# A change to a kernel

A Trainium2 kernel in raw Bass. Each change is traced through the code before it is run; then its result is given, and at the end why.

## The inputs

From the reference program:

~~~python
kernel_name = 'mk_adaln_d1_jaxref_r4_82917f'
_drawn_inputs = setup_inputs
def setup_inputs(seed: int=0):
    np.random.seed(seed)
    _w = jnp.asarray
    def _L0_attn_setup():
        import jax, jax.numpy as jnp
        import numpy as np
        B, S, DIN, DIM = (1, 1024, 256, 256)
        NH, NKV = (16, 4)
        HD = DIM // NH
        GS = NH // NKV
        key = jax.random.key(seed)
        ks = jax.random.split(key, 5)
        def w(k, shape, fan_in):
            return jax.random.normal(k, shape, jnp.float32) * fan_in ** (-0.5)
        return {'x': jax.random.normal(ks[0], (B, S, DIN), jnp.float32), 'wq': w(ks[1], (DIM, DIN), DIN), 'wk': w(ks[2], (NKV * HD, DIN), DIN), 'wv': w(ks[3], (NKV * HD, DIN), DIN), 'wo': w(ks[4], (DIM, DIM), DIM)}
    _L0_attn_in = _L0_attn_setup()
    def _L0_ffn_setup():
        import jax, jax.numpy as jnp
        import numpy as np
        HIDDEN = 256
        INTER = 1024
        key = jax.random.key(seed)
        k1, k2, k3, k4, k5 = jax.random.split(key, 5)
        hidden_states = jax.random.normal(k1, (4, 512, HIDDEN), dtype=jnp.float32)
        W1 = jax.random.normal(k2, (HIDDEN, INTER), dtype=jnp.float32) * (1.0 / np.sqrt(HIDDEN))
        b1 = jax.random.normal(k3, (INTER,), dtype=jnp.float32) * 0.02
        W2 = jax.random.normal(k4, (INTER, HIDDEN), dtype=jnp.float32) * (1.0 / np.sqrt(INTER))
        b2 = jax.random.normal(k5, (HIDDEN,), dtype=jnp.float32) * 0.02
        return {'hidden_states': hidden_states, 'W1': W1, 'b1': b1, 'W2': W2, 'b2': b2}
    _L0_ffn_in = _L0_ffn_setup()
    _L0_c = _w((lambda *s: np.random.randn(*s).astype(np.float32) * 0.05)(2, 256))
    _L0_wmod = _w((lambda *s: np.random.randn(*s).astype(np.float32) * 0.05)(256, 6 * 256) * 256 ** (-0.5))
    _d = {'L0_attn_x': _L0_attn_in['x'], 'L0_attn_wq': _L0_attn_in['wq'], 'L0_attn_wk': _L0_attn_in['wk'], 'L0_attn_wv': _L0_attn_in['wv'], 'L0_attn_wo': _L0_attn_in['wo'], 'L0_ffn_W1': _L0_ffn_in['W1'], 'L0_ffn_b1': _L0_ffn_in['b1'], 'L0_ffn_W2': _L0_ffn_in['W2'], 'L0_ffn_b2': _L0_ffn_in['b2'], 'L0_c': _L0_c, 'L0_wmod': _L0_wmod}
    _x0 = _d['L0_attn_x']
    _d['L0_attn_x'] = jax.random.normal(jax.random.fold_in(jax.random.key(seed), 1), (2, 2048, 256), dtype=_x0.dtype)
    del _x0
    return _d
def setup_inputs(seed=0):
    import zlib
    import numpy as np
    out = dict(_drawn_inputs(seed))
    spreads = {}
    factors = {'L0_ffn_b1': 8.0, 'L0_ffn_b2': 8.0}
    for name, (base, spread) in spreads.items():
        noise = np.random.default_rng([zlib.crc32(name.encode()), seed]).standard_normal(out[name].shape)
        drawn = base * np.exp(spread * noise) if base else spread * noise
        out[name] = jnp.asarray(drawn.astype(out[name].dtype))
    for name, factor in factors.items():
        out[name] = (out[name] * factor).astype(out[name].dtype)
    return out
~~~

## The kernel

This version passes the check below. Parts that the changes do not touch are left out, as marked.

~~~python
from contextlib import ExitStack
import numpy as np
import concourse.bass as bass
from concourse import mybir
F32 = mybir.dt.float32
F32R = mybir.dt.float32r
BF16 = mybir.dt.bfloat16
ACT = mybir.ActivationFunctionType
ALU = mybir.AluOpType
AX_X = mybir.AxisListType.X
B, S, D = 2, 2048, 256
HEADS, GROUPS, HD = 16, 4, 16
GH = HEADS // GROUPS
INTER = 1024
EPS = 1e-5
SCALE = float(HD) ** -0.5
P = 128
CHUNK = 512
CT = CHUNK // P
CHUNKS = S // CHUNK
TILES = S // P
DH = D // P
MT = INTER // P
HALF_HEADS = HEADS // DH
Q_PARTS = (0, 0, 0, 1, 1, 2)
K_PARTS = (0, 1, 2, 0, 1, 0)
ROWS = len(Q_PARTS) * HD
SHIFT_ROWS = ROWS + 2
VW = 32
RING = 3
BEGUN = 1
DMA = 16
NEG = -3.0e38
BANKS = 8
MISC = 7
SCORE_BANKS = (0, 1, 2)
MAX_BANKS = (3, 4, 5)
OUT_BANK = 6
SPLIT = ()
PIECES = {"q": DH, "kv": DH, "wo": 2, "up": DH, "down": MT}
LEAD = 2.4
SCALES = 6
PROBS = 3
VALUES = 1.95
XN = 1
def columns(c, j):
    return CHUNK - max(0, j - CT * c) * P
def te_time(step):
    if step[0] == "scores":
        return columns(step[1], step[3])
    if step[0] == "values":
        return 4 * columns(step[1], step[3]) + 100
    if step[0] == "fill":
        return (3 if step[1] in SPLIT else 4) * CHUNK if step[1] in PIECES else 2 * CHUNK
    return 0
def ve_time(step):
    _, c, _, _, i, k = step
    return CHUNK + 64 if k < c else (i + 1) * P + 64
def make_plan():
    def fill(what, c, count):
        return [("fill", what, c, n, p) for n in range(count) for p in range(PIECES.get(what, 1))]
    def maxima(c, g):
        return [("max", c, g, m, i, k) for m in range(GH) for i in range(CT) for k in range(c + 1)]
    def project(c):
        steps = fill("kv", c, 1) + fill("q", c, 1) + [("middle", "kv", c, 0)]
        return steps + fill("q", c, DH)[DH:] + [("middle", "q", c, 0)] + fill("v", c, 1) + [("middle", "q", c, 1)]
    def stats(kind, c):
        return [(kind, c, i) for i in range(CT)]
# ... lines 69 to 73 left out
    def spread(steps, begin, end):
        for n, step in enumerate(steps):
            placed.append((begin + (n + 0.5) * (end - begin) / len(steps), len(placed), step))
# ... lines 77 to 113 left out
    middle, begin = [], 0
# ... lines 115 to 119 left out
        load = sum(ve_time(s) for s in steps)
# ... lines 121 to 128 left out
        begin = stop
    middle += [s for _, _, s in base[begin:]]
    for n in range(SCALES):
        placed_scale = 1 + 2.3 * n
        spot = next(k for k, s in enumerate(middle) if s[0] == "scores" and unit_of[s[1:4]] >= placed_scale)
        middle.insert(spot, ("scale", n))
    middle = [("load", CHUNKS - 1), ("shifts", 1)] + middle
    end = CHUNKS - 1
    maxima_0 = maxima(0, 0)
    loads = [("load", c) for c in range(CHUNKS - 1)]
    rows = [("negmax", 0, 0), ("maxrows", 0, 0)]
    intro = loads + stats("ln1", 0) + fill("mod", 0, 1) + [("shifts", 0)] + stats("xn1", 0) + fill("xT", 0, DH)
    intro += project(0) + fill("gate", 0, B) + [("split_up",)] + maxima_0 + rows
    turn = {}
    for ahead_too in (True, False):
        def ahead(steps):
            return steps if ahead_too else []
        up, down = fill("up", end, MT), fill("down", end, CT // 2)
        steps = ahead(loads + stats("ln1", 0) + [("shifts", 0)]) + [("fill", "oT", *rounds[-1], 0)]
# ... lines 148 to 150 left out
        for n, piece in enumerate(up):
# ... lines 152 to 155 left out
    return intro, middle + turn[True], middle + turn[False]
def ends(step):
    return step[0] == "fill" and step[4] == PIECES.get(step[1], 1) - 1
class Tally:
    def __init__(self, sections, count, base=0, chosen=None):
        self.base, self.upto, total = base, [], []
        for sec, steps in enumerate(sections):
            upto, sum_ = {}, 0
            for step in steps:
                sum_ += count(step) if count else step in chosen[sec]
                upto[step] = sum_
            self.upto.append(upto)
            total.append(sum_)
        self.intro, self.body = total[0], total[1]
    def value(self, sec, b, k):
        if sec == INTRO:
            return self.base + k
        return b * self.body + (self.intro + self.base + k)
    def before(self, sec, b):
        return self.value(sec, b, 0)
    def at(self, sec, b, step, plus=0):
        return self.value(sec, b, self.upto[sec][step] + plus)
INTRO, BODY, LAST = range(3)
def banks(sections):
    found, ring = [], (MISC,) + SCORE_BANKS
    for steps in sections:
        units = [n for n, s in enumerate(steps) if s[0] == "values"]
        here, turn = {}, 0
        for n, step in enumerate(steps):
            if step[0] == "fill" and step[:4] not in here:
                beside = units and n < units[-1]
                here[step[:4]] = MISC if beside else ring[turn % len(ring)]
                turn += not beside
        found.append(here)
    return found
def adaln_block(nc, x, w_q, w_kv, w_o, w_up, b_up, w_down, b_down, cond, w_mod, out):
# ... lines 192 to 196 left out
    def steps(kind, *rest):
        return lambda s: s[:1 + len(rest)] == (kind, *rest)
    def tally(select, by=1, base=0):
        return Tally(sections, lambda s: by if select(s) else 0, base)
    def last_tile(s, *kinds):
        return s[0] in kinds and s[2] == CT - 1
    def splits(s):
        return ends(s) and s[1] in ("q", "kv")
    def column(s):
        return s[3] if s[1] == "q" else DH
    fills = tally(ends, base=BEGUN)
# ... lines 208 to 223 left out
    xns = tally(lambda s: last_tile(s, "xn1", "xn2"))
    projections = tally(splits)
    stacks = [tally(lambda s, n=n: splits(s) and column(s) == n, DMA * len(Q_PARTS), DMA) for n in range(DH + 1)]
    vTs = tally(lambda s: ends(s) and s[1] == "kv")
    oTs = tally(lambda s: ends(s) and s[1] == "oT")
    biases = tally(lambda s: last_tile(s, "xn2"))
    scaled = tally(steps("scale"))
    shifted = [tally(steps("shifts", n)) for n in range(2)]
    with ExitStack() as ctx:
        def sb(name, shape, dt=F32):
            return ctx.enter_context(nc.sbuf_tensor(name, shape, dt))
        def sem(name):
            return ctx.enter_context(nc.semaphore(name))
        psum = ctx.enter_context(nc.psum_tensor("psum", [P, BANKS, CHUNK], F32))
        wq = sb("wq", [P, DH, D])
        wkv = sb("wkv", [P, DH, P])
        wo = sb("wo", [P, DH, D])
        wup = sb("wup", [P, DH, INTER])
        wdown = sb("wdown", [P, MT, D])
        wmod = sb("wmod", [P, DH, 6 * D])
        bup = sb("bup", [P, MT])
        bdown = sb("bdown", [P, D])
        wo_g = sb("wo_g", [P, DH, D])
        wdown_g = sb("wdown_g", [P, MT, D])
        bdown_g = sb("bdown_g", [P, D])
        cnd = sb("cnd", [P, DH, B])
        cnd_e = sb("cnd_e", [P, DH, B])
        cnd_r = sb("cnd_r", [P, DH, B])
# ... lines 252 to 254 left out
        shifts = sb("shifts", [P, 2, 2 * DH])
        gate = sb("gate", [P, B, 2 * D])
# ... lines 257 to 264 left out
        var_eps = sb("var_eps", [P, CT])
        neg_mean = sb("neg_mean", [P, CT])
        rstd = sb("rstd", [P, CT])
        shift = sb("shift", [P, CT])
        xn = sb("xn", [P, CT, D])
        hT = sb("hT", [P, DH, CHUNK])
        part = [sb(f"part{n}", [P, DH + 1, CHUNK], BF16) for n in range(3)]
        rest = sb("rest", [P, DH + 1, CHUNK])
        vT = sb("vT", [GROUPS * HD, CHUNK])
        q_stack = sb("q_stack", [P, 2, HEADS, CHUNK], BF16)
        k_stack = sb("k_stack", [P, GROUPS, S], BF16)
        values = sb("values", [P, TILES, GROUPS, VW])
        scratch = sb("scratch", [P, RING, CHUNK], BF16)
# ... lines 278 to 281 left out
        probs = sb("probs", [P, PROBS, GH, CHUNK])
        o_sb = sb("o_sb", [P, CHUNK])
        inv_sum = sb("inv_sum", [P, CT, GH])
        ctx_tok = sb("ctx_tok", [P, CT, GROUPS, GH * HD])
        ctxT = sb("ctxT", [P, DH, CHUNK])
        relu = sb("relu", [P, MT, CHUNK])
        gate_pos, gate_abs = relu[:, 0, :], relu[:, 1, :]
        s_cond = sem("cond_loaded")
        s_small = sem("biases_loaded")
        s_wmod = sem("wmod_loaded")
        s_wq = sem("wq_loaded")
        s_wffn = sem("wo_wffn_loaded")
        s_x = [sem(f"x_loaded{c}") for c in range(CHUNKS)]
        s_stack = [sem(f"stack_loaded{n}") for n in range(DH + 1)]
        s_negrow = sem("neg_rows_in_stack")
        s_out = [sem(f"out_stored{c}") for c in range(CHUNKS)]
        s_fill = sem("fill_ready")
        s_drained = [sem(f"bank_drained{n}") for n in range(BANKS)]
# ... lines 300 to 315 left out
        s_gate = sem("gate_steps")
        s_scaled = sem("weights_scaled")
        s_ln = sem("ln_steps")
        s_var = sem("var_ready")
        s_rstd = sem("rstd_ready")
        s_xn = sem("xn_ready")
        s_bias = sem("down_bias_added")
        s_hi = sem("high_part_ready")
        s_mid = sem("mid_part_ready")
        s_lo = sem("low_part_ready")
        s_vT = sem("vT_ready")
        s_apart = sem("waits_standing_alone")
        s_inv = sem("inv_sum_ready")
        def unit_columns(c, j):
            return max(0, j - CT * c) * P
        def slices(m, n=P):
            return slice(m * n, (m + 1) * n)
        def fill_end(what, c, n):
            return ("fill", what, c, n, PIECES.get(what, 1) - 1)
        def shape_oT(bank):
            return psum[:, bank, :].rearrange("p (i m v) -> p i m v", i=CT, m=GH)
        def batch_of(sec, b, step):
            ahead = step[0] == "shifts" and step[1] == 0 or step[0] == "ln1" and step[1] == 0 \
                or step[0] == "load" and step[1] < CHUNKS - 1
            return b + 1 if sec == BODY and ahead else b
        def ring_wait(eng, semaphore, tally, sec, b, n):
            eng.wait_ge(semaphore, tally.value(sec, b, max(n + 1, RING)))
        def wait_drained(eng, sec, b, what, c, n):
            bank = bank_in[sec][("fill", what, c, n)]
            eng.wait_ge(s_drained[bank], drains[bank].at(sec, b, fill_end(what, c, n)))
        def wait_filled(eng, sec, b, step):
            eng.wait_ge(s_fill, fills.at(sec, b, step))
        def wait_apart(eng, semaphore, value):
            eng.wait_ge(semaphore, value)
            eng.sem_inc(s_apart, 1)
        block = ctx.enter_context(nc.Block())
        @block.sync
        def _(sp):
            for s in s_out + s_stack + [s_negrow]:
                sp.sem_inc(s, DMA)
            for s in s_drained + [s_fill, s_o]:
                sp.sem_inc(s, BEGUN)
            def emit(sec, b):
                for step in sections[sec]:
                    kind = step[0]
                    if kind == "load":
                        c, of = step[1], batch_of(sec, b, step)
                        sp.wait_ge(s_out[c], 2 * DMA * of + DMA)
                        sp.dma_start(xs[:, c], x[bass.ds(of, 1), slices(c, CHUNK), :]
                                     .rearrange("a (t p) d -> p (a t) d", p=P)).then_inc(s_x[c], DMA)
                    elif splits(step):
                        _, what, c, _, _ = step
                        n = column(step)
                        parts = Q_PARTS if n < DH else K_PARTS
                        for p, written in enumerate((s_hi, s_mid, s_lo)):
                            sp.wait_ge(written, projections.at(sec, b, step))
                            for r in (r for r, q in enumerate(parts) if q == p):
                                if n < DH:
                                    sp.dma_start(q_stack[slices(r, HD), c % 2, slices(n, HALF_HEADS), :],
                                                 part[p][:, n, :]).then_inc(s_stack[n], DMA)
                                else:
                                    sp.dma_start(k_stack[slices(r, HD), :, slices(c, CHUNK)],
                                                 part[p][P // 2:P, n, :]).then_inc(s_stack[n], DMA)
                    elif kind == "maxrows":
                        _, c, g = step
                        sp.wait_ge(s_max_free, frees.at(sec, b, step))
                        sp.dma_start(q_stack[ROWS:SHIFT_ROWS, c % 2, slices(g, GH), :],
                                     neg_rows[:]).then_inc(s_negrow, DMA)
                    elif ends(step) and step[1] == "down":
                        _, _, c, n, _ = step
                        wait_drained(sp, sec, b, "down", c, n)
                        sp.dma_start(out[bass.ds(b, 1), slices(2 * c + n, CHUNK // 2), :]
                                     .rearrange("a (t p) d -> p (a t) d", p=P),
                                     xs[:, c, slices(n, 2), :]).then_inc(s_out[c], DMA)
            emit(INTRO, 0)
            with sp.Fori(0, B - 1) as b:
                emit(BODY, b)
            emit(LAST, B - 1)
            for c in range(CHUNKS):
                sp.wait_ge(s_out[c], 2 * DMA * B + DMA)
        @block.gpsimd
        def _(pool):
# ... lines 398 to 417 left out
            pool.wait_ge(s_silu, 1)
            nc.gpsimd.tensor_copy(silu_rep[:], silu[:].unsqueeze(3).to_broadcast([P, DH, B, P])).then_inc(s_rep, 1)
            def emit(sec, b):
                for step in sections[sec]:
                    kind = step[0]
                    if last_tile(step, "ln1", "ln2"):
                        pool.wait_ge(s_var, norms.at(sec, b, step))
                        nc.gpsimd.tensor_tensor(rstd[:], var_eps[:], mhalf[:], ALU.pow).then_inc(s_rstd, 1)
                        pool.wait_ge(s_rstd, rstds.at(sec, b, step, -1))
                        nc.gpsimd.tensor_tensor(shift[:], neg_mean[:], rstd[:], ALU.mult).then_inc(s_rstd, 1)
                    elif last_tile(step, "xn2"):
                        c = step[1]
                        pool.wait_ge(s_xn, xns.at(sec, b, step))
                        if c == 0:
                            pool.wait_ge(s_scaled, scaled.at(sec, b, ("scale", 1)))
                        nc.gpsimd.tensor_tensor(xs[:, c], xs[:, c],
                                                bdown_g[:].unsqueeze(1).to_broadcast([P, CT, D]),
                                                ALU.add).then_inc(s_bias, 1)
                    elif kind == "scale":
                        n = step[1]
                        if n == 0:
                            pool.wait_ge(s_gate, 5 * B)
                            pool.wait_ge(s_wffn, 3 * DMA)
                            pool.wait_ge(s_small, 2 * DMA)
                            wait_apart(pool, s_fill, fills.before(sec, b))
                        ga, gb = (gate[:, bass.ds(b, 1), slices(k, D)] for k in range(2))
                        if n == 0:
                            nc.gpsimd.tensor_tensor(wo_g[:], wo[:], ga.to_broadcast([P, DH, D]),
                                                    ALU.mult).then_inc(s_scaled, 1)
                        elif n == 1:
                            nc.gpsimd.tensor_tensor(bdown_g[:].unsqueeze(1), bdown[:].unsqueeze(1), gb,
                                                    ALU.mult).then_inc(s_scaled, 1)
                        else:
                            k = slices(n - 2, MT // (SCALES - 2))
                            nc.gpsimd.tensor_tensor(wdown_g[:, k, :], wdown[:, k, :],
                                                    gb.to_broadcast([P, MT // (SCALES - 2), D]),
                                                    ALU.mult).then_inc(s_scaled, 1)
                    elif splits(step):
                        n = column(step)
                        pool.wait_ge(s_mid, projections.at(sec, b, step))
                        nc.gpsimd.tensor_tensor(part[2][:, n, :], rest[:, n, :], part[1][:, n, :],
                                                ALU.subtract).then_inc(s_lo, 1)
                    elif kind == "scores" and step[1:4] in diagonal and step[4] % 2:
                        _, c, g, j, h = step
                        u, first = unit_no[(c, g, j)], unit_columns(c, j)
                        wait_apart(pool, s_exp, exps.at(sec, b, step))
                        p = probs[:, u % PROBS, h - 1:h + 1, first:first + P]
                        nc.gpsimd.affine_select(out=p, in_=p, compare_op=ALU.is_ge, fill=0.0, base=0,
                                                pattern=[[0, 2], [1, P]],
                                                channel_multiplier=-1).then_inc(s_masked, 1)
            emit(INTRO, 0)
            with pool.Fori(0, B - 1) as b:
                emit(BODY, b)
            emit(LAST, B - 1)
        @block.scalar
        def _(act):
            for k in range(DH):
                act.dma_start(cnd[:, k, :], cond[slices(k), :]).then_inc(s_cond, DMA)
            act.dma_start(wmod[:], w_mod.rearrange("(k p) n -> p k n", p=P)).then_inc(s_wmod, DMA)
            for w, src, done in ((wq, w_q, s_wq), (wkv, w_kv, s_wq), (wo, w_o, s_wffn),
                                 (wup, w_up, s_wffn), (wdown, w_down, s_wffn)):
                act.dma_start(w[:], src.rearrange("(k p) n -> p k n", p=P)).then_inc(done, DMA)
            act.dma_start(bup[:], b_up).then_inc(s_small, DMA)
            act.dma_start(bdown[:], b_down.partition_broadcast(P)).then_inc(s_small, DMA)
            act.sem_inc(s_exp, RING)
            act.wait_ge(s_cond, DH * DMA)
            nc.scalar.activation(cnd_e[:], cnd[:], ACT.Exp, scale=-1.0).then_inc(s_cexp, 1)
            def split_high(sec, b, step, n):
                act.wait_ge(s_stack[n], stacks[n].at(sec, b, step, -DMA * len(Q_PARTS)))
                wait_filled(act, sec, b, step)
                bank = bank_in[sec][step[:4]]
                nc.scalar.activation(part[0][:, n, :], psum[:, bank, :], ACT.Copy).then_inc(s_hi, 1)
            def emit(sec, b):
                for step in sections[sec]:
                    kind = step[0]
                    if kind == "scores":
                        _, c, g, j, h = step
                        u, first = unit_no[(c, g, j)], unit_columns(c, j)
                        n = u * GH + h
                        act.wait_ge(s_scores, scores.at(sec, b, step))
                        nc.scalar.activation(probs[:, u % PROBS, h, first:], psum[:, SCORE_BANKS[n % RING], first:],
                                             ACT.Exp, scale=SCALE).then_inc(s_exp, 1)
                    elif kind in ("xn1", "xn2"):
                        _, c, i = step
                        if i == 0:
                            act.wait_ge(s_rstd, rstds.at(sec, b, ("ln" + kind[2], c, CT - 1)))
                            act.wait_ge(s_fill, fills.at(sec, b, step))
                        last = nc.scalar.activation(xn[:, i, :], xs[:, c, i, :], ACT.Identity,
                                                    scale=rstd[:, i:i + 1], bias=shift[:, i:i + 1])
                        if i == CT - 1:
                            last.then_inc(s_xn, 1)
                    elif kind == "values" and step[3] == CT * (step[1] + 1) - 1:
                        act.wait_ge(s_pv, rounds.at(sec, b, step))
                        nc.scalar.activation(o_sb[:], psum[:, OUT_BANK, :], ACT.Copy).then_inc(s_o, 1)
                    elif kind == "middle":
                        _, what, c, n = step
                        wait_drained(act, sec, b, what, c, n)
                        n = n if what == "q" else DH
                        nc.scalar.activation(part[1][:, n, :], rest[:, n, :], ACT.Copy).then_inc(s_mid, 1)
                    if not ends(step):
                        continue
                    _, what, c, n, _ = step
                    bank = bank_in[sec][step[:4]]
                    src, done = psum[:, bank, :], s_drained[bank]
                    if what in ("xT", "hT"):
                        norm = ("xT", "hT").index(what)
                        if c == 0:
                            act.wait_ge(s_shifts[norm], shifted[norm].at(sec, b, ("shifts", norm)))
                        wait_filled(act, sec, b, step)
                        nc.scalar.activation(hT[:, n, :], src, ACT.Identity, scale=shifts[:, norm, DH + n:DH + n + 1],
                                             bias=shifts[:, norm, n:n + 1]).then_inc(done, 1)
                    elif what == "q":
                        split_high(sec, b, step, n)
                    elif what == "kv":
                        wait_filled(act, sec, b, step)
                        nc.scalar.activation(vT[:], psum[0:P // 2, bank, :], ACT.Copy).then_inc(s_vT, 1)
                        split_high(sec, b, step, DH)
                    elif what == "ctxT":
                        wait_filled(act, sec, b, step)
                        nc.scalar.activation(ctxT[:, n, :], src, ACT.Copy).then_inc(done, 1)
                    elif what == "up":
                        wait_filled(act, sec, b, step)
                        nc.scalar.activation(relu[:, n, :], src, ACT.Relu, bias=bup[:, n:n + 1]).then_inc(done, 1)
            emit(INTRO, 0)
            with act.Fori(0, B - 1) as b:
# ... lines 543 to 545 left out
        def _(dve):
            dve.sem_inc(s_max_free, RING)
            pair_of_ones = float(np.array([0x3F803F80], np.uint32).view(np.float32)[0])
            nc.vector.memset(k_stack[ROWS:SHIFT_ROWS, :, :].bitcast(F32), pair_of_ones).then_inc(s_const, 1)
            def emit(sec, b):
                for step in sections[sec]:
# ... lines 552 to 576 left out
                    elif kind == "maxrows":
                        _, c, g = step
                        n = maxes.upto[sec][step] - 1
                        dve.wait_ge(s_negrow, negrows.at(sec, b, step, -DMA))
                        dve.wait_ge(s_max_ready, maxes.at(sec, b, step))
                        nc.vector.tensor_copy(neg_rows[:], psum[:].bitcast(BF16)[0:2 * GH * CT, MAX_BANKS[n % RING], 0:P])\
                            .then_inc(s_max_free, 1)
                    elif kind in ("ln1", "ln2"):
                        _, c, i = step
                        if kind == "ln1":
                            dve.wait_ge(s_x[c], DMA * batch_of(sec, b, step) + DMA)
                        else:
                            wait_drained(dve, sec, b, "wo", c, i // 2)
                        last = nc.vector.bn_stats(stats[:, i, :], xs[:, c, i, :])
                        if i == CT - 1:
                            last.then_inc(s_ln, 1)
                            wait_apart(dve, s_ln, lns.at(sec, b, step, -2))
                            for t in range(CT):
                                last = nc.vector.bn_aggr(mv[:, t, :], stats[:, t, :])
                            last.then_inc(s_ln, 1)
                            dve.wait_ge(s_ln, lns.at(sec, b, step, -1))
                            nc.vector.tensor_scalar(neg_mean[:], mv[:, :, 0], -1.0, None, ALU.mult).then_inc(s_ln, 1)
                            nc.vector.tensor_scalar(var_eps[:], mv[:, :, 1], EPS, None, ALU.add).then_inc(s_var, 1)
                    elif kind == "shifts":
                        norm = step[1]
                        if sec == INTRO:
                            dve.wait_ge(s_mod, 2)
                        elif norm == 0:
                            wait_drained(dve, sec, b, "xT", CHUNKS - 1, DH - 1)
                        else:
                            bank = bank_in[BODY][("fill", "hT", CHUNKS - 1, DH - 1)]
                            dve.wait_ge(s_drained[bank], drains[bank].before(sec, b))
                        dve.sem_inc(s_apart, 1)
                        nc.vector.tensor_copy(shifts[:, norm, :].unsqueeze(2),
# ... lines 611 to 641 left out
                    elif splits(step):
                        n = column(step)
                        dve.wait_ge(s_hi, projections.at(sec, b, step))
                        nc.vector.tensor_tensor(rest[:, n, :], psum[:, bank, :], part[0][:, n, :],
                                                ALU.subtract).then_inc(done, 1)
                    elif what == "v":
                        wait_filled(dve, sec, b, step)
                        nc.vector.tensor_copy(values[:, slices(c, CT), :, 0:HD],
                                              psum[:, bank, 0:CT * GROUPS * HD]
                                              .rearrange("p (t g d) -> p t g d", t=CT, g=GROUPS)).then_inc(done, 1)
                    elif what == "oT":
                        o = shape_oT(bank)
                        wait_filled(dve, sec, b, step)
                        nc.vector.reciprocal(inv_sum[:], o[:, :, :, HD]).then_inc(s_inv, 1)
                        dve.wait_ge(s_inv, oTs.at(sec, b, step))
                        nc.vector.tensor_tensor(ctx_tok[:, :, n, :].rearrange("p i (m d) -> p i m d", m=GH),
                                                o[:, :, :, 0:HD],
                                                inv_sum[:].unsqueeze(3).to_broadcast([P, CT, GH, HD]),
                                                ALU.mult).then_inc(done, 1)
                    elif what in ("wo", "down"):
                        if what == "down":
                            dve.wait_ge(s_bias, biases.at(sec, b, ("xn2", c, CT - 1)))
                        wait_filled(dve, sec, b, step)
                        to = xs[:, c, slices(n, 2), :]
                        nc.vector.tensor_tensor(to, psum[:, bank, :].rearrange("p (t d) -> p t d", t=2), to,
                                                ALU.add).then_inc(done, 1)
            emit(INTRO, 0)
            with dve.Fori(0, B - 1) as b:
                emit(BODY, b)
            emit(LAST, B - 1)
        @block.tensor
        def _(pe):
            pe.wait_ge(s_const, 7)
            pe.wait_ge(s_wmod, DMA)
            def emit(sec, b):
                for step in sections[sec]:
                    kind = step[0]
                    if kind == "scores":
                        _, c, g, j, h = step
                        first = unit_columns(c, j)
                        n = scores.upto[sec][step] - 1
                        if n == 0:
                            for bank in SCORE_BANKS:
                                pe.wait_ge(s_drained[bank], drains[bank].before(sec, b))
                        if j == 0 and h == 0:
                            pe.wait_ge(s_negrow, negrows.before(sec, b) if c == g == 0
                                       else negrows.at(sec, b, ("maxrows", c, g)))
                        ring_wait(pe, s_exp, scores, sec, b, n)
                        nc.tensor.matmul(psum[:, SCORE_BANKS[n % RING], first:], k_stack[0:SHIFT_ROWS, g, slices(j)],
                                         q_stack[0:SHIFT_ROWS, c % 2, GH * g + h, first:],
                                         start=True, stop=True).then_inc(s_scores, 1)
                    elif kind == "values":
                        _, c, g, j = step
                        u, first = unit_no[(c, g, j)], unit_columns(c, j)
                        if j == 0:
                            pe.wait_ge(s_o, outs.value(sec, b, GROUPS * c + g))
                        if j == 0 and c > 0:
                            wait_drained(pe, sec, b, "v", c, 0)
# ... lines 700 to 738 left out
                    if piece == 0:
                        pe.wait_ge(s_drained[bank], drains[bank].at(sec, b, fill_end(what, c, n), -1))
                    if what == "mod":
                        pe.wait_ge(s_silu, 1)
                        for col, (which, half) in enumerate((w, h) for w in (0, 1, 3, 4) for h in range(DH)):
                            for k in range(DH):
                                last = nc.tensor.matmul(to[:, slices(col, B)], wmod[:, k, slices(which * DH + half)],
                                                        silu[:, k, :], start=(k == 0), stop=(k == DH - 1))
                    elif what == "gate":
                        pe.wait_ge(s_rep, 1)
                        for col, which in enumerate((2, 5)):
                            for k in range(DH):
# ... lines 751 to 753 left out
                    elif what in ("xT", "hT"):
                        pe.wait_ge(s_xn, xns.at(sec, b, ("xn1" if what == "xT" else "xn2", c, CT - 1)))
                        for i in range(CT):
                            last = nc.tensor.transpose(to[:, slices(i)], xn[:, i, slices(n)], ident[:])
                    elif what in ("q", "kv"):
                        if what == "kv":
                            wait_drained(pe, sec, b, "xT", c, piece)
                        if what == "kv" and sec == INTRO:
                            pe.wait_ge(s_wq, 2 * DMA)
                        w = wq[:, piece, slices(n)] if what == "q" else wkv[:, piece, :]
                        last = nc.tensor.matmul(to, w, hT[:, piece, :], start=(piece == 0), stop=(piece == DH - 1))
                    elif what == "v":
                        wait_apart(pe, s_vT, vTs.at(sec, b, fill_end("kv", c, 0)))
                        for i in range(CT):
                            last = nc.tensor.transpose(to[:, slices(i, GROUPS * HD)], vT[:, slices(i)],
                                                       ident[0:GROUPS * HD, 0:GROUPS * HD])
                    elif what == "oT":
                        pe.wait_ge(s_o, outs.value(sec, b, GROUPS * c + n + 1))
                        for i in range(CT):
                            last = nc.tensor.transpose(to[:, slices(i)], o_sb[:, slices(i)], ident[:])
                    elif what == "ctxT":
                        wait_drained(pe, sec, b, "oT", c, GROUPS - 1)
                        for i in range(CT):
                            last = nc.tensor.transpose(to[:, slices(i)],
                                                       ctx_tok[:, i].rearrange("p g d -> p (g d)")[:, slices(n)],
                                                       ident[:])
                    elif what == "wo":
                        if c == 0 and n == 0 and piece == 0:
                            pe.wait_ge(s_scaled, scaled.at(sec, b, ("scale", 0)))
                        for k in range(DH):
                            if n == 0 and piece == 0:
                                wait_drained(pe, sec, b, "ctxT", c, k)
                            last = nc.tensor.matmul(to[:, slices(piece, D)], ctxT[:, k, slices(2 * n + piece)],
                                                    wo_g[:, k, :], start=(k == 0), stop=(k == DH - 1))
                    elif what == "up":
                        if n == 0:
                            wait_drained(pe, sec, b, "hT", c, piece)
                        last = nc.tensor.matmul(to, wup[:, piece, slices(n)], hT[:, piece, :],
                                                start=(piece == 0), stop=(piece == DH - 1))
                    elif what == "down":
                        if c == 0 and n == 0 and piece == 0:
                            pe.wait_ge(s_scaled, scaled.at(sec, b, ("scale", SCALES - 1)))
                        i, quarter = divmod(piece, MT // 2)
                        for k in range(2 * quarter, 2 * quarter + 2):
                            if n == i == 0:
                                wait_drained(pe, sec, b, "up", c, k)
                            last = nc.tensor.matmul(to[:, slices(i, D)], relu[:, k, slices(2 * n + i)],
                                                    wdown_g[:, k, :], start=(k == 0), stop=(k == MT - 1))
                    if ends(step):
                        last.then_inc(s_fill, 1)
            emit(INTRO, 0)
            with pe.Fori(0, B - 1) as b:
                emit(BODY, b)
            emit(LAST, B - 1)
def kernel(L0_attn_x, L0_attn_wq, L0_attn_wk, L0_attn_wv, L0_attn_wo, L0_ffn_W1, L0_ffn_b1, L0_ffn_W2, L0_ffn_b2,
# ... lines 809 to 811 left out
    def by_channel(w, heads):
        return w.reshape(heads, HD, D).transpose(1, 0, 2).reshape(heads * HD, D)
    wq = np.asarray(L0_attn_wq).reshape(DH, HALF_HEADS * HD, D)
    w_q = np.concatenate([by_channel(w, HALF_HEADS) for w in wq], 0).T
    w_kv = np.concatenate([np.asarray(L0_attn_wv), by_channel(np.asarray(L0_attn_wk), GROUPS)], 0).T
# ... lines 817 to 824 left out
    args = [nc.dram_tensor(name, a.shape, mybir.dt.from_np(a.dtype), kind="ExternalInput").ap()
            for name, a in arrays.items()]
    out = nc.dram_tensor("out", (B, S, D), F32, kind="ExternalOutput").ap()
# ... lines 828 to 831 left out
~~~

## The check

Each version is built for the chip and then run in the instruction-level simulator with its race detector on. The run must end, and the outputs must be finite and agree with the reference within bounds. A version can fail by a data race, a semaphore race, a deadlock, NaN or inf, wrong values, a read of memory that it has not written, or a refusal by the build. The simulator fills memory that was never written with NaN and refuses most reads of bytes that still belong to an earlier tile.

## Change 1, to the kernel above

~~~diff
--- before.py
+++ after.py
@@ -36,7 +36,7 @@
 SCORE_BANKS = (0, 1, 2)
 MAX_BANKS = (3, 4, 5)
 OUT_BANK = 6
-SPLIT = ()
+SPLIT = ("q", "kv", "up")
 PIECES = {"q": DH, "kv": DH, "wo": 2, "up": DH, "down": MT}
 LEAD = 2.4
 SCALES = 6
@@ -132,13 +132,13 @@
         placed_scale = 1 + 2.3 * n
         spot = next(k for k, s in enumerate(middle) if s[0] == "scores" and unit_of[s[1:4]] >= placed_scale)
         middle.insert(spot, ("scale", n))
-    middle = [("load", CHUNKS - 1), ("shifts", 1)] + middle
+    middle = [("load", CHUNKS - 1), ("load_back",), ("shifts", 1)] + middle
     end = CHUNKS - 1
     maxima_0 = maxima(0, 0)
     loads = [("load", c) for c in range(CHUNKS - 1)]
     rows = [("negmax", 0, 0), ("maxrows", 0, 0)]
     intro = loads + stats("ln1", 0) + fill("mod", 0, 1) + [("shifts", 0)] + stats("xn1", 0) + fill("xT", 0, DH)
-    intro += project(0) + fill("gate", 0, B) + [("split_up",)] + maxima_0 + rows
+    intro += [("split", "qkv")] + project(0) + fill("gate", 0, B) + [("split", "up")] + maxima_0 + rows
     turn = {}
     for ahead_too in (True, False):
         def ahead(steps):
@@ -227,6 +227,7 @@
     vTs = tally(lambda s: ends(s) and s[1] == "kv")
     oTs = tally(lambda s: ends(s) and s[1] == "oT")
     biases = tally(lambda s: last_tile(s, "xn2"))
+    hs = tally(lambda s: ends(s) and s[1] in ("xT", "hT"))
     scaled = tally(steps("scale"))
     shifted = [tally(steps("shifts", n)) for n in range(2)]
     with ExitStack() as ctx:
@@ -235,14 +236,10 @@
         def sem(name):
             return ctx.enter_context(nc.semaphore(name))
         psum = ctx.enter_context(nc.psum_tensor("psum", [P, BANKS, CHUNK], F32))
-        wq = sb("wq", [P, DH, D])
-        wkv = sb("wkv", [P, DH, P])
-        wo = sb("wo", [P, DH, D])
-        wup = sb("wup", [P, DH, INTER])
-        wdown = sb("wdown", [P, MT, D])
-        wmod = sb("wmod", [P, DH, 6 * D])
+        wq = [sb(f"wq{n}", [P, DH, D], F32R) for n in range(2)]
+        wkv = [sb(f"wkv{n}", [P, DH, P], F32R) for n in range(2)]
+        wup = [sb(f"wup{n}", [P, DH, INTER], F32R) for n in range(2)]
         bup = sb("bup", [P, MT])
-        bdown = sb("bdown", [P, D])
         wo_g = sb("wo_g", [P, DH, D])
         wdown_g = sb("wdown_g", [P, MT, D])
         bdown_g = sb("bdown_g", [P, D])
@@ -268,6 +265,7 @@
         shift = sb("shift", [P, CT])
         xn = sb("xn", [P, CT, D])
         hT = sb("hT", [P, DH, CHUNK])
+        h_parts = [sb(f"h_part{n}", [P, DH, CHUNK], F32R) for n in range(2)]
         part = [sb(f"part{n}", [P, DH + 1, CHUNK], BF16) for n in range(3)]
         rest = sb("rest", [P, DH + 1, CHUNK])
         vT = sb("vT", [GROUPS * HD, CHUNK])
@@ -285,12 +283,17 @@
         ctx_tok = sb("ctx_tok", [P, CT, GROUPS, GH * HD])
         ctxT = sb("ctxT", [P, DH, CHUNK])
         relu = sb("relu", [P, MT, CHUNK])
-        gate_pos, gate_abs = relu[:, 0, :], relu[:, 1, :]
+        wmod = relu[:, 0:6, :].rearrange("p m n -> p (m n)").rearrange("p (k n) -> p k n", k=DH)
+        gate_pos, gate_abs = relu[:, 6, :], relu[:, 7, :]
+        wup_raw = probs[:, 0].rearrange("p h n -> p (h n)").rearrange("p (k n) -> p k n", k=DH)
+        wq_raw = probs[:, 1, 0].rearrange("p (k n) -> p k n", k=DH)
+        wkv_raw = probs[:, 1, 1, 0:DH * P].rearrange("p (k n) -> p k n", k=DH)
         s_cond = sem("cond_loaded")
-        s_small = sem("biases_loaded")
+        s_bup = sem("bup_loaded")
         s_wmod = sem("wmod_loaded")
         s_wq = sem("wq_loaded")
-        s_wffn = sem("wo_wffn_loaded")
+        s_wup = sem("wup_loaded")
+        s_wback = sem("w_back_loaded")
         s_x = [sem(f"x_loaded{c}") for c in range(CHUNKS)]
         s_stack = [sem(f"stack_loaded{n}") for n in range(DH + 1)]
         s_negrow = sem("neg_rows_in_stack")
@@ -319,6 +322,10 @@
         s_var = sem("var_ready")
         s_rstd = sem("rstd_ready")
         s_xn = sem("xn_ready")
+        s_h_hi = sem("h_high_part_ready")
+        s_h = sem("h_parts_ready")
+        s_w_hi = sem("weight_high_part_ready")
+        s_w = sem("weight_parts_ready")
         s_bias = sem("down_bias_added")
         s_hi = sem("high_part_ready")
         s_mid = sem("mid_part_ready")
@@ -348,6 +355,8 @@
         def wait_apart(eng, semaphore, value):
             eng.wait_ge(semaphore, value)
             eng.sem_inc(s_apart, 1)
+        def split_weights(which):
+            return [(wkv, wkv_raw), (wq, wq_raw)] if which == "qkv" else [(wup, wup_raw)]
         block = ctx.enter_context(nc.Block())
         @block.sync
         def _(sp):
@@ -358,7 +367,12 @@
             def emit(sec, b):
                 for step in sections[sec]:
                     kind = step[0]
-                    if kind == "load":
+                    if kind == "load_back":
+                        sp.wait_ge(s_fill, fills.before(sec, b))
+                        sp.dma_start(wo_g[:], w_o.rearrange("(k p) n -> p k n", p=P)).then_inc(s_wback, DMA)
+                        sp.dma_start(bdown_g[:], b_down.partition_broadcast(P)).then_inc(s_wback, DMA)
+                        sp.dma_start(wdown_g[:], w_down.rearrange("(k p) n -> p k n", p=P)).then_inc(s_wback, DMA)
+                    elif kind == "load":
                         c, of = step[1], batch_of(sec, b, step)
                         sp.wait_ge(s_out[c], 2 * DMA * of + DMA)
                         sp.dma_start(xs[:, c], x[bass.ds(of, 1), slices(c, CHUNK), :]
@@ -437,19 +451,17 @@
                         n = step[1]
                         if n == 0:
                             pool.wait_ge(s_gate, 5 * B)
-                            pool.wait_ge(s_wffn, 3 * DMA)
-                            pool.wait_ge(s_small, 2 * DMA)
-                            wait_apart(pool, s_fill, fills.before(sec, b))
+                            wait_apart(pool, s_wback, 3 * DMA * b + 3 * DMA)
                         ga, gb = (gate[:, bass.ds(b, 1), slices(k, D)] for k in range(2))
                         if n == 0:
-                            nc.gpsimd.tensor_tensor(wo_g[:], wo[:], ga.to_broadcast([P, DH, D]),
+                            nc.gpsimd.tensor_tensor(wo_g[:], wo_g[:], ga.to_broadcast([P, DH, D]),
                                                     ALU.mult).then_inc(s_scaled, 1)
                         elif n == 1:
-                            nc.gpsimd.tensor_tensor(bdown_g[:].unsqueeze(1), bdown[:].unsqueeze(1), gb,
+                            nc.gpsimd.tensor_tensor(bdown_g[:].unsqueeze(1), bdown_g[:].unsqueeze(1), gb,
                                                     ALU.mult).then_inc(s_scaled, 1)
                         else:
                             k = slices(n - 2, MT // (SCALES - 2))
-                            nc.gpsimd.tensor_tensor(wdown_g[:, k, :], wdown[:, k, :],
+                            nc.gpsimd.tensor_tensor(wdown_g[:, k, :], wdown_g[:, k, :],
                                                     gb.to_broadcast([P, MT // (SCALES - 2), D]),
                                                     ALU.mult).then_inc(s_scaled, 1)
                     elif splits(step):
@@ -473,12 +485,9 @@
         def _(act):
             for k in range(DH):
                 act.dma_start(cnd[:, k, :], cond[slices(k), :]).then_inc(s_cond, DMA)
-            act.dma_start(wmod[:], w_mod.rearrange("(k p) n -> p k n", p=P)).then_inc(s_wmod, DMA)
-            for w, src, done in ((wq, w_q, s_wq), (wkv, w_kv, s_wq), (wo, w_o, s_wffn),
-                                 (wup, w_up, s_wffn), (wdown, w_down, s_wffn)):
-                act.dma_start(w[:], src.rearrange("(k p) n -> p k n", p=P)).then_inc(done, DMA)
-            act.dma_start(bup[:], b_up).then_inc(s_small, DMA)
-            act.dma_start(bdown[:], b_down.partition_broadcast(P)).then_inc(s_small, DMA)
+            for w, src, done in ((wmod, w_mod, s_wmod), (wq_raw, w_q, s_wq), (wkv_raw, w_kv, s_wq), (wup_raw, w_up, s_wup)):
+                act.dma_start(w, src.rearrange("(k p) n -> p k n", p=P)).then_inc(done, DMA)
+            act.dma_start(bup[:], b_up).then_inc(s_bup, DMA)
             act.sem_inc(s_exp, RING)
             act.wait_ge(s_cond, DH * DMA)
             nc.scalar.activation(cnd_e[:], cnd[:], ACT.Exp, scale=-1.0).then_inc(s_cexp, 1)
@@ -509,6 +518,14 @@
                     elif kind == "values" and step[3] == CT * (step[1] + 1) - 1:
                         act.wait_ge(s_pv, rounds.at(sec, b, step))
                         nc.scalar.activation(o_sb[:], psum[:, OUT_BANK, :], ACT.Copy).then_inc(s_o, 1)
+                    elif kind == "split":
+                        if step[1] == "qkv":
+                            act.wait_ge(s_wq, 2 * DMA)
+                        else:
+                            act.wait_ge(s_wup, DMA)
+                            act.wait_ge(s_bup, DMA)
+                        for parts, raw in split_weights(step[1]):
+                            nc.scalar.activation(parts[0][:], raw, ACT.Copy).then_inc(s_w_hi, 1)
                     elif kind == "middle":
                         _, what, c, n = step
                         wait_drained(act, sec, b, what, c, n)
@@ -526,6 +543,8 @@
                         wait_filled(act, sec, b, step)
                         nc.scalar.activation(hT[:, n, :], src, ACT.Identity, scale=shifts[:, norm, DH + n:DH + n + 1],
                                              bias=shifts[:, norm, n:n + 1]).then_inc(done, 1)
+                        wait_drained(act, sec, b, what, c, n)
+                        nc.scalar.activation(h_parts[0][:, n, :], hT[:, n, :], ACT.Copy).then_inc(s_h_hi, 1)
                     elif what == "q":
                         split_high(sec, b, step, n)
                     elif what == "kv":
@@ -597,6 +616,11 @@
                             dve.wait_ge(s_ln, lns.at(sec, b, step, -1))
                             nc.vector.tensor_scalar(neg_mean[:], mv[:, :, 0], -1.0, None, ALU.mult).then_inc(s_ln, 1)
                             nc.vector.tensor_scalar(var_eps[:], mv[:, :, 1], EPS, None, ALU.add).then_inc(s_var, 1)
+                    elif kind == "split":
+                        for n, (parts, raw) in enumerate(split_weights(step[1])):
+                            dve.wait_ge(s_w_hi, n + 1 if step[1] == "qkv" else 3)
+                            nc.vector.tensor_tensor(parts[1][:], raw, parts[0][:].bitcast(F32),
+                                                    ALU.subtract).then_inc(s_w, 1)
                     elif kind == "shifts":
                         norm = step[1]
                         if sec == INTRO:
@@ -658,6 +682,10 @@
                                                 o[:, :, :, 0:HD],
                                                 inv_sum[:].unsqueeze(3).to_broadcast([P, CT, GH, HD]),
                                                 ALU.mult).then_inc(done, 1)
+                    elif what in ("xT", "hT"):
+                        dve.wait_ge(s_h_hi, hs.at(sec, b, step))
+                        nc.vector.tensor_tensor(h_parts[1][:, n, :], hT[:, n, :], h_parts[0][:, n, :].bitcast(F32),
+                                                ALU.subtract).then_inc(s_h, 1)
                     elif what in ("wo", "down"):
                         if what == "down":
                             dve.wait_ge(s_bias, biases.at(sec, b, ("xn2", c, CT - 1)))
@@ -673,6 +701,10 @@
         def _(pe):
             pe.wait_ge(s_const, 7)
             pe.wait_ge(s_wmod, DMA)
+            def split_product(to, w, h, start, stop):
+                nc.tensor.matmul(to, w[0], h[0], start=start, stop=False)
+                nc.tensor.matmul(to, w[1], h[0], start=False, stop=False)
+                return nc.tensor.matmul(to, w[0], h[1], start=False, stop=stop)
             def emit(sec, b):
                 for step in sections[sec]:
                     kind = step[0]
@@ -757,11 +789,11 @@
                             last = nc.tensor.transpose(to[:, slices(i)], xn[:, i, slices(n)], ident[:])
                     elif what in ("q", "kv"):
                         if what == "kv":
-                            wait_drained(pe, sec, b, "xT", c, piece)
+                            pe.wait_ge(s_h, hs.at(sec, b, fill_end("xT", c, piece)))
                         if what == "kv" and sec == INTRO:
-                            pe.wait_ge(s_wq, 2 * DMA)
-                        w = wq[:, piece, slices(n)] if what == "q" else wkv[:, piece, :]
-                        last = nc.tensor.matmul(to, w, hT[:, piece, :], start=(piece == 0), stop=(piece == DH - 1))
+                            pe.wait_ge(s_w, 2)
+                        w = [w[:, piece, slices(n)] for w in (wq if what == "q" else wkv)]
+                        last = split_product(to, w, [h[:, piece, :] for h in h_parts], piece == 0, piece == DH - 1)
                     elif what == "v":
                         wait_apart(pe, s_vT, vTs.at(sec, b, fill_end("kv", c, 0)))
                         for i in range(CT):
@@ -787,9 +819,10 @@
                                                     wo_g[:, k, :], start=(k == 0), stop=(k == DH - 1))
                     elif what == "up":
                         if n == 0:
-                            wait_drained(pe, sec, b, "hT", c, piece)
-                        last = nc.tensor.matmul(to, wup[:, piece, slices(n)], hT[:, piece, :],
-                                                start=(piece == 0), stop=(piece == DH - 1))
+                            pe.wait_ge(s_h, hs.at(sec, b, fill_end("hT", c, piece)))
+                            pe.wait_ge(s_w, 3)
+                        last = split_product(to, [w[:, piece, slices(n)] for w in wup],
+                                             [h[:, piece, :] for h in h_parts], piece == 0, piece == DH - 1)
                     elif what == "down":
                         if c == 0 and n == 0 and piece == 0:
                             pe.wait_ge(s_scaled, scaled.at(sec, b, ("scale", SCALES - 1)))
~~~

### Trace

1. Hunks in order.
 - `SPLIT` gains q, kv and up, so `te_time` drops from 4 to 3 times CHUNK for them.
 - `("load_back",)` joins `middle`. `("split_up",)` becomes `("split", "up")`, and `("split", "qkv")` is added before `project(0)`.
 - Tally `hs` counts finished xT/hT fills.
 - wq, wkv and wup become pairs of F32R tensors. wo, wdown, wmod and bdown vanish as buffers. `h_parts` is new.
 - `wmod` becomes a view of relu slots 0–5, and gate_pos/gate_abs move to slots 6 and 7. wup_raw, wq_raw and wkv_raw are views of probs.
 - Semaphores s_small and s_wffn go; s_bup, s_wup, s_wback, s_h_hi, s_h, s_w_hi and s_w come.
 - SP reloads wo_g, bdown_g and wdown_g, and Pool scales them in place.
 - ACT's starting loads change. ACT and DVE gain weight and hT splits. PE uses `split_product`.

2. Shapes of the views. relu[:, 0:6, :] holds 6 × 512 = 3072 fp32, and wmod needs 2 × 1536 = 3072. probs[:, 0] holds 4 × 512 = 2048 = 2 × 1024 for wup_raw. probs[:, 1, 0] holds 512 = 2 × 256. wkv_raw takes 256 = 2 × 128 of probs[:, 1, 1]. gate_pos has 512 columns, as slot 0 had. All are fp32 and disjoint. Space per partition: 34 KiB removed, 22 + 8 = 30 KiB added, so it shrinks.

3. New step tuples. Does a one- or two-element step break a selector? `last_tile` tests `s[0] in kinds` before `s[2]`, `ends` tests "fill" before `s[4]`, `splits` begins with `ends`, and `steps` slices. `banks` looks only at fill and values. In `middle`, the spot search reads `s[1:4]` only for scores. No index fails.

4. Weight split. ACT waits `s_wq` for 2 × 16, copies wkv then wq, and s_w_hi reaches 1 and 2. DVE waits `n + 1`, that is 1 then 2, in the same list order, and raises s_w to 2. PE's kv in INTRO waits `s_w, 2`. For up, ACT waits s_wup 16 and s_bup 16, s_w_hi reaches 3, DVE waits 3, s_w becomes 3, and up at n == 0 waits 3. Each of these semaphores is incremented by one engine only, or by DMAs whose whole sum is awaited. Step order places split qkv before `project(0)`, and ACT needs only DMAs there, so no cycle arises. bup was guarded by s_small through Pool; the relu activation on ACT itself now follows ACT's own s_bup wait.

5. Are the raw weights in probs overwritten early? The first exp of unit 0 writes probs[:, 0] after `s_scores`. That score matmul, at c == g == 0 and j == h == 0, waits `negrows.before`, which includes INTRO's maxrows DMA. SP issues that DMA after s_max_free, raised by DVE's maxrows copy, later on DVE than both splits. The Trainium skill's PSUM page calls the VectorE queue strict FIFO, so the subtracts that read the raw bytes come first. ACT's own reads raise `s_w_hi`, which DVE waits for before those subtracts, so the same chain puts them ahead of the exps. Unit 1, over wq_raw and wkv_raw, comes later still. A memset of probs among the left-out Pool lines cannot be judged.

6. wmod in relu. Its readers are the mod and gate fills of INTRO on PE. The first relu write waits for an up fill, later on PE. gate_pos and gate_abs are slots 6 and 7, untouched by the wmod DMA. Relu slot 6 is written by up n = 6 in BODY. Are the gate steps done by then? Pool's scale 0 waits `s_gate, 5 * B`, PE's first wo waits scale 0, then DVE adds it, ln2, xn2, hT and up follow. The chain is complete.

7. load_back, first trip (BODY, b = 0). SP waits `fills.before`, meaning every INTRO fill; no user of wo_g, bdown_g or wdown_g exists before it. Three DMAs each give 16 to s_wback. Pool waits 48 × 0 + 48 = 48, the full sum, so no partial count can satisfy it. Then scale 0 to 5 work in place; each element is read and written by one instruction, and destination and source coincide exactly.

8. load_back, second trip (LAST, b = 1). SP waits all fills up to the end of BODY, so PE has finished reading wo_g and wdown_g. bdown_g is read by Pool, which s_fill does not cover. Is Pool's last bias add ordered? SP earlier handled the down steps of chunk 3 in `turn`, each with `wait_drained(sp, sec, b, "down", c, n)`. DVE raises that only after `s_bias` at xn2 of chunk 3, which is the last Pool read of bdown_g. So the order holds through SP. Pool then waits 96, which needs both rounds' DMAs. The removed s_fill wait on Pool is covered by SP's wait followed by s_wback.

9. Deadlock on load_back? SP stalls at the section's start until all earlier fills are done. The SP copies those fills need (stacks, maxrows) were issued earlier in SP's order, and PE needs no later SP step to finish them. DVE's and ACT's waits in the old section likewise point backwards.

10. hT split, RAW. ACT writes hT[n] with `done`, then waits `wait_drained(act, …)` for its own increment, then writes h_parts[0] and raises s_h_hi. DVE waits `hs.at`, 1, 2, and so on in step order, subtracts, and raises s_h. PE waits the same index for kv piece 0 and 1, and for up n = 0 piece 0 and 1. q pieces and later up fills follow on PE. One increment per xT/hT end on each semaphore matches `hs`, base 0.

11. hT and h_parts, WAR. Can ACT rewrite hT[n] for hT of chunk c while DVE still reads the xT value? ACT waits the new transposes' fill. PE issued these after kv, which waited s_h for both pieces, so DVE had finished. For xT after hT the same runs through up. PE's reads of h_parts must precede the rewrite too: the tensor page states that matmuls complete in program order, so the new transposes' fill covers earlier q, kv and up products, provided the plan puts xT of the next chunk after the last up. The old kernel's single hT needed that as well; the deciding make_plan lines are left out.

12. Operands. Both matmul operands of `split_product` are F32R, written as F32R by ACT or DVE, and reads by DVE use `.bitcast(F32)` of equal size. Output is one 512-column fp32 bank on 128 partitions. start is true only on the first product of piece 0, and stop only on the third of piece 1; the middle ones accumulate. wkv with `slices(0)` is columns 0–127, the full width. The new DVE subtracts' inputs all lie in SBUF at partition 0. GpSimd touches no PSUM.

13. Values. hi + lo reproduces the fp32 number nearly, and the dropped product is lo × lo. w0·h0 + w1·h0 + w0·h1 is present, so even an F32R with few mantissa bits leaves a small error, provided that ACT's write rounds. The Trainium skill does not say how wide F32R is.

14. DVE's new `xT/hT` branch is reached unless a left-out earlier branch takes it; formerly DVE had no printed work there. Names wo, wdown, bdown and s_small no longer appear in printed lines.

15. Weighing: no printed line gives a fault. The riskiest new access is the DMA into bdown_g in LAST, closed by SP's `wait_drained(sp, sec, b, "down", c, n)` behind `s_bias`. What remains uncertain is the shifted plan and F32R accuracy. The forecast is a pass.

Verdict before the run: it passes the check (chance of passing: 84 in 100).

### Result

The version passed the check.

## Why change 1 passed

A near version failed with a data race:

~~~text
RaceCondition: Single-core race (core 0)
READ(bup) without proper synchronization with prior op WRITE(bup) that updates bup_loaded to 16, but this READ only waited on bup_loaded >= 0. The prior op is SDMA packets on HWDGE queue of Activation (qActDynamicHW) engines 0,1,2,3,4,5,6,7,8,9,10,11,12,13,14,15 (#6 on engine 0).
Prior Instruction I-1375 : ACT DMACopy out=[dt.float32@bup_set:[[8, 128], [1, 8]]] in=[dt.float32@b_up_set:[[8, 128], [1, 8]]] queue=qActDynamicHW mode=Copy oob_is_err=True cce_op=AluOpType.bypass single_packet=False ant_dge_precooked=True  update:S[bup_loaded]+=16
[cut]
~~~

From that version to this one:

~~~diff
--- before.py
+++ after.py
@@ -290,5 +290,5 @@
         wkv_raw = probs[:, 1, 1, 0:DH * P].rearrange("p (k n) -> p k n", k=DH)
         s_cond = sem("cond_loaded")
-        s_small = sem("bup_loaded")
+        s_bup = sem("bup_loaded")
         s_wmod = sem("wmod_loaded")
         s_wq = sem("wq_loaded")
@@ -488,5 +488,5 @@
             for w, src, done in ((wmod, w_mod, s_wmod), (wq_raw, w_q, s_wq), (wkv_raw, w_kv, s_wq), (wup_raw, w_up, s_wup)):
                 act.dma_start(w, src.rearrange("(k p) n -> p k n", p=P)).then_inc(done, DMA)
-            act.dma_start(bup[:], b_up).then_inc(s_small, DMA)
+            act.dma_start(bup[:], b_up).then_inc(s_bup, DMA)
             act.sem_inc(s_exp, RING)
             act.wait_ge(s_cond, DH * DMA)
@@ -520,5 +520,9 @@
                         nc.scalar.activation(o_sb[:], psum[:, OUT_BANK, :], ACT.Copy).then_inc(s_o, 1)
                     elif kind == "split":
-                        act.wait_ge(*(s_wq, 2 * DMA) if step[1] == "qkv" else (s_wup, DMA))
+                        if step[1] == "qkv":
+                            act.wait_ge(s_wq, 2 * DMA)
+                        else:
+                            act.wait_ge(s_wup, DMA)
+                            act.wait_ge(s_bup, DMA)
                         for parts, raw in split_weights(step[1]):
                             nc.scalar.activation(parts[0][:], raw, ACT.Copy).then_inc(s_w_hi, 1)
~~~

The easiest place to break was the first read of `bup`, in the Relu activation with `bias=bup[:, n:n + 1]`. In the original kernel Pool's `pool.wait_ge(s_small, 2 * DMA)` at scale 0 protected it, through `s_scaled`, PE's first wo product and the chain on to the up fill. The change removes that wait along with the bdown buffer.

Now `act.wait_ge(s_bup, DMA)` stands in the `("split", "up")` step of INTRO, on ACT itself, ahead of every Relu in ACT's order. `s_bup` gets one DMA of 16, so the full count means the whole load has landed; the DMA page says only the full count does.

The near version's "split" branch waited only for `s_wq` or `s_wup`. Its message names the pair: the write by I-1375, "updates bup_loaded to 16", and a read of `bup` that "only waited on bup_loaded >= 0". The reading instruction is cut off; it is likely that Relu, the only printed reader. The deciding rule comes from the message: a read needs proper synchronization with the DMA that wrote its bytes, such as a wait on that DMA's semaphore, directly or through other engines. Waiting for `s_wup` does not stand in for it, since ACT issues the load of `bup` after the one that `s_wup` counts, and a wait for an earlier DMA says nothing of a later one.

The trace in hindsight. The forecast was right. Step 4 decided it: "bup was guarded by s_small through Pool; the relu activation on ACT itself now follows ACT's own s_bup wait." The final step ranked the `bdown_g` reload as riskiest instead; the near run shows `bup` was a live hazard, already closed in step 4. The sums recount: 34 KiB removed, 30 KiB added, `s_wback` 48 then 96. Step 11 rested on left-out `make_plan` lines for the placement of xT after the last up, step 8 partly on the left-out placing of the down steps, and step 13 on a guess about rounding to F32R. The pass settles these for the simulator only; behaviour on the chip was not run.

To carry over. When a change removes a buffer together with the wait that covered its load, check what else that semaphore counted, and find for each such load a remaining wait that reaches its first reader.
